# A change to a kernel

A Trainium2 kernel in raw Bass. Each change is traced through the code before it is run; then its result is given, and at the end why.

## The inputs

From the reference program:

~~~python
kernel_name = 'mk_adaln_d1_jaxref_r4_cf4cc1'
~~~

The reference program's inputs, by name, type and shape:

~~~text
L0_attn_x: float32 [4, 2048, 256]
L0_attn_Wq: float32 [256, 256]
L0_attn_Wk: float32 [256, 256]
L0_attn_Wv: float32 [256, 256]
L0_attn_Wo: float32 [256, 256]
L0_ffn_norm_gamma: float32 [256]
L0_ffn_slot_norm_gamma: float32 [256]
L0_ffn_slot_embeds: float32 [8, 128, 256]
L0_ffn_w1: float32 [8, 256, 1024]
L0_ffn_b1: float32 [8, 1024]
L0_ffn_w2: float32 [8, 1024, 256]
L0_ffn_b2: float32 [8, 256]
L0_c: float32 [4, 256]
L0_wmod: float32 [256, 1536]
~~~

## The kernel

This version passes the check below. Parts that the changes do not touch are left out, as marked.

~~~python
import concourse.bass as bass
from concourse import mybir
from contextlib import ExitStack
import numpy as np
B, T, D = 4, 2048, 256
H, HD = 16, 16
P = 128
NT = T // P
NC = 4
CH = T // NC
KD = D // P
E, S, HID = 8, 128, 1024
# ... lines 13 to 19 left out
NMX = 3
NST = 3
# ... lines 22 to 25 left out
HG = 4
NG = H // HG
# ... lines 28 to 33 left out
FIRST_STEP = [STEPS.index((k, 0)) for k in range(NK)]
LAST_STEP = [FIRST_STEP[k] + steps_of_chunk(k) - 1 for k in range(NK)]
def diagonal(s):
    k, j = STEPS[s]
    return max(j - 4 * (k % NC), -1)
UNITS = []
for _s in range(NSTEP):
    _r = max(diagonal(_s), 0)
    _n = {0: 1, 1: 1, 2: 2, 3: 4}[_r]
    UNITS += [(_s, _h, _n, CH - _r * P) for _h in range(0, HG, _n)]
SU = len(UNITS)
FIRST_UNIT = [[u[0] for u in UNITS].index(s) for s in range(NSTEP)]
# ... lines 46 to 53 stand in the diff
            for r in range(4):
                yield k, h, "full", r, kc
ROWS_BEHIND = 4
MAXES = []
for _k in range(NK):
    _of = list(max_units_of_chunk(_k))
    if _k:
        _of.insert(ROWS_BEHIND, (_k - 1, 0, "rows", 0, 0))
# ... lines 62 to 67 stand in the diff
FIRST_WITH_MAXES = 7
EARLY = FIRST_MAX[2]
def early_by(n):
    return EARLY * (n + 1 - FIRST_WITH_MAXES) // (NT - FIRST_WITH_MAXES)
def blocks_in_tile(n):
    return range(early_by(n - 1), min(early_by(n), early_by(n - 1) + E // 2)) if n >= FIRST_WITH_MAXES else range(0)
FIRST_EARLY = ROWS_AT[0] + 1
def early_of(b):
    return EARLY if b else FIRST_EARLY
def values_by(b, i):
    return EARLY + 2 * (i + 1) + i // 2 if b else FIRST_EARLY
def max_pace(b):
    behind = 8
    goals = [(0, values_by(b, 7))] + [(FIRST_UNIT[FIRST_STEP[k]], min(MU, ROWS_AT[k] + behind)) for k in range(1, NK - 1)]
    goals.append((FIRST_UNIT[FIRST_STEP[NK - 1]] - behind, MU))
    corners = [goals[0]]
    while corners[-1] != goals[-1]:
# ... lines 85 to 89 left out
    return out + [MU] * (SU - len(out))
MAXES_BY = [max_pace(b) for b in range(B)]
# ... lines 92 to 104 left out
QU = 2 * NC
HIDDEN_BANK = [6, 0]
BESIDE = [("turn", 0, 0), ("turn", 0, 1), ("turn", 1, 0), ("turn", 1, 1),
# ... lines 108 to 112 left out
def bank_beside(x):
    return NST + x % NMX
PROJ_BANK = [bank_beside(BESIDE.index(("project", i // 2, i % 2))) for i in range(6)] + [6, 7]
RSETS = 5
SETS_OF_BATCH = [5, 3, 3, 3]
def set_of(b, i):
    return i % SETS_OF_BATCH[b]
def set_parked(b, i):
    before = [(d, j) for d in range(b + 1) for j in range(QU) if d < b or j <= i]
    return 32 * sum(set_of(d, j) == set_of(b, i) for d, j in before)
def adaln_block(nc, x, Wq, Wk, Wv, Wo, norm_gamma, slot_gamma, slot_embeds, w1, b1, w2, b2, cond, wmod,
# ... lines 124 to 126 left out
    x1_park = nc.dram_tensor("x1_park", (B, P, NT * D), f32, kind="Internal").ap()
    q_park = nc.dram_tensor("q_parts", (PROWS, H, T), bf16, kind="Internal").ap()
    k_park = nc.dram_tensor("k_parts", (PROWS + PARTS, H, T), bf16, kind="Internal").ap()
    negc_park = nc.dram_tensor("negated_token_maxima", (NT, P), f32, kind="Internal").ap()
    mod_park = nc.dram_tensor("modulation", (B, 4 * D), f32, kind="Internal").ap()
    nc.disable_value_cache = True
    ctx = ExitStack()
    with ctx:
        def sb(name, shape, dt=f32):
            return ctx.enter_context(nc.sbuf_tensor(name, shape, dt))
        def sem(name):
            return ctx.enter_context(nc.semaphore(name))
# ... lines 139 to 146 left out
        identb = sb("identb", [P, P], bf16)
        maskTb = sb("maskTb", [P, HG, P], bf16)
        maskb = sb("maskb", [P, 4, P], bf16)
# ... lines 150 to 154 left out
        veps = sb("veps", [P, NT])
        neghalf = sb("neghalf", [P, NT])
        stats = sb("stats", [P, NT, 6])
        mv = sb("mv", [P, NT, 2])
        rstd = sb("rstd", [P, NT])
        ssq = sb("ssq", [P, NT])
        rnorm = sb("rnorm", [P, NT])
        pm = sb("pm", [P, 2, HG, 4, 5])
        negm = sb("negm", [P, HG, 4])
        negr = sb("negr", [P, HG, 4])
        negp = sb("negp", [P, HG, PARTS, 4], bf16)
        nrow = sb("nrow", [PARTS * HG * 4, 3, P], bf16)
        rden = sb("rden", [P, 4, HG])
        negc = sb("negc", [P, NT])
        negcT = sb("negcT", [NT, P])
# ... lines 170 to 174 left out
        diag = sb("diag", [P, 4, P])
        table = sb("table", [P, 2, T])
        R1 = sb("R1", [P, 16384])
        R2 = sb("R2", [P, 16384])
        R3 = sb("R3", [P, 4104])
        R4 = sb("R4", [P, 4096])
        def view(r, a, n, dt=f32):
            v = r[:, a:a + n]
            return v if dt == f32 else v.bitcast(dt)
        kst = [view(R1, 8192 * i, 4096, bf16).rearrange("p (h t) -> p h t", h=HG) for i in range(2)]
# ... lines 185 to 190 stand in the diff
        xh = view(R4, 0, 4096).rearrange("p (t d) -> p t d", d=D)
        hT = view(R1, 8192, 4096).rearrange("p (k t) -> p k t", k=KD)
        rope = [view(R4, 0, 2048), view(R4, 2048, 2048), view(R3, 0, 2048), view(R2, 14336, 2048), view(R1, 14336, 2048)]
        rope_prod = [v.rearrange("p (n t) -> p n t", t=CH) for v in rope]
        rope_out = [v[:, 0:1024] for v in rope]
        rope_part = [[v[:, 1024 + 512 * j:1536 + 512 * j].bitcast(bf16) for j in range(2)] for v in rope]
        rope_rest = [v[:, 0:512].bitcast(bf16) for v in rope]
        rope_parts = [v[:, 1024:2048].bitcast(bf16).rearrange("p (x t) -> p x t", t=CH) for v in rope]
        OT = view(R3, 0, 4096).rearrange("p (k t) -> p k t", k=KD)
        xn = otok
        xnT = OT
        squares = [view(R2, 14336 + 1024 * i, 1024).rearrange("p (r d) -> p r d", d=D) for i in range(2)]
        L = view(R1, 0, 16384).rearrange("p (n m) -> p n m", m=M)
        diags = [diag[:, :, :], wogT[:, :, :].rearrange("p k (a t) -> p (k a) t", t=P)]
        EcT = view(R2, 0, 16384).rearrange("p (e t) -> p e t", e=E)
        negcb = view(R3, 0, 2048)
        negMb = view(R3, 2048, 1024)
        rdb = view(R3, 3072, 1024)
        slotsT = view(R3, 0, 2048).rearrange("p (k m) -> p k m", k=KD)
        eo = view(R3, 2048, E * (D + 1)).rearrange("p (e d) -> p e d", e=E)
        NR = 3
        w1s = [view(R1, 4096 * i, 2048).rearrange("p (k h) -> p k h", k=KD) for i in range(NR)]
        w2s = [view(R1, 4096 * i + 2048, 2048).rearrange("p (j d) -> p j d", j=JH) for i in range(NR)]
        b2b = view(R1, 12288, 2048).rearrange("p (e d) -> p e d", e=E)
        hTe = [view(R1, 14336 + 1024 * i, 1024).rearrange("p (j s) -> p j s", j=JH) for i in range(2)]
        x1 = view(R1, 12288, 4096).rearrange("p (t d) -> p t d", d=D)
        pw = view(R2, 0, 2048).rearrange("p (w r d) -> p w r d", w=4, r=2)
        pse = view(R3, 2048, 2048).rearrange("p (e d) -> p e d", e=E)
        wmod_sb = view(R2, 4096, 3072).rearrange("p (k n) -> p k n", k=KD)
        psg = view(R2, 13824, 256)
        pb1 = view(R2, 7424, 128)
        pc = view(R2, 7552, 256)
        pmaskT = view(R2, 7808, 128)
        psq = view(R2, 7936, 256)
        psquares = view(R2, 6144, 1024, bf16).rearrange("p (e d) -> p e d", e=E)
        pmask = view(R2, 3072, 512)
        pones = view(R2, 2048, 1024, bf16)
        mrow = view(R1, 12288, 1024).rearrange("p (n d) -> p n d", d=D)
        gate_sign = view(R1, 13312, 512).rearrange("p (n d) -> p n d", d=D)
        gate_mag = view(R1, 13824, 512).rearrange("p (n d) -> p n d", d=D)
        ps = ctx.enter_context(nc.psum_tensor("ps", [P, 8, 512], f32))
# ... lines 232 to 266 left out
        s_p0 = sem("first_part_ready")
        s_r2 = sem("first_rest_ready")
        s_p1 = sem("second_part_ready")
        s_p2 = [sem(f"third_part_ready_{n}") for n in "qk"]
        s_pk = [sem(f"parts_parked{i}") for i in range(RSETS)]
        s_ldf = [sem(f"first_group_loaded{c}") for c in range(NC)]
        s_v = sem("v_in_psum")
        s_vf = sem("v_evacuated")
        s_vone = sem("value_ones_preset")
        s_ld = [sem(f"group_loaded{i}") for i in range(2)]
# ... lines 277 to 282 stand in the diff
        s_pvq = sem("step_weighted")
        s_ev = sem("chunk_evacuated")
        s_ot = sem("output_transposed")
        s_on = sem("chunk_output_ready")
        s_wog = sem("gated_projection_ready")
        s_xr = sem("residual_loaded")
        s_pj = sem("projection_in_psum")
        s_x1 = sem("x1_ready")
        s_var = sem("ln2_variances_ready")
        s_sd = sem("ln2_deviations_ready")
# ... lines 293 to 339 left out
        def load_group(eng, g, tokens, loaded):
            heads = slice(HG * g, HG * g + HG)
# ... lines 342 to 355 left out
        def _(sp):
# ... lines 357 to 370 left out
            def qkv_transfers(b):
                for c in range(NC):
                    tokens = slice(c * CH, (c + 1) * CH)
                    for qk in range(2):
# ... lines 375 to 377 left out
                        sp.wait_ge(s_p1, b * QU + i + 1)
                        sp.dma_start(park[:, first:first + 4, tokens], rope_parts[set_of(b, i)]).then_inc(s_pk[set_of(b, i)], 16)
                        sp.wait_ge(s_p2[qk], b * NC + c + 1)
                        sp.dma_start(park[:, third:third + 2, tokens],
                                     rope_rest[set_of(b, i)].rearrange("p (x t) -> p x t", t=CH)).then_inc(s_pk[set_of(b, i)], 16)
                    if c == 0:
                        sp.wait_ge(s_ones, 16)
                        if b:
                            sp.wait_ge(s_y, b * E)
                    for i in (2 * c, 2 * c + 1):
                        sp.wait_ge(s_pk[set_of(b, i)], set_parked(b, i))
                    load_group(sp, 0, tokens, s_ldf[c])
            qkv_transfers(0)
# ... lines 391 to 397 stand in the diff
                for k in range(NK):
                    load_bias(k)
                    if k == 13:
                        sp.wait_ge(s_st, b * SU + (LAST_UNIT_OF_CHUNK[3 * NC - 1] + 1))
                        sp.dma_start(xres, x[b].rearrange("(t p) d -> p t d", p=P)).then_inc(s_xr, 16)
                    if b == 0 and k == 1:
                        sp.wait_ge(s_mrow, 1)
                        sp.dma_start(mod_park, mrow[0:B, :, :].rearrange("p n d -> p (n d)")).then_inc(s_mpark, 16)
                        sp.wait_ge(s_mpark, 16)
                    if k == (0 if b else 1):
                        sp.wait_ge(s_o, b * NT) if b else None
# ... lines 409 to 446 left out
        def _(pe):
            mm, tr = nc.tensor.matmul, nc.tensor.transpose
# ... lines 449 to 461 left out
            for i, q in enumerate((0, 1, 6, 7, 2, 3, 8, 9)):
                for f in range(KD):
                    last = mm(ps[:, 4, P + i * B:P + i * B + B], wmod_sb[:, f, q * P:(q + 1) * P], siluT[:, f, :],
# ... lines 465 to 474 left out
            def project(b, i):
# ... lines 476 to 478 left out
                if c:
                    pe.wait_ge(s_rab, b * QU + i - 1)
                elif b and qk:
                    pe.wait_ge(s_eo, b * E)
                elif b == 0 and qk:
                    pe.wait_ge(s_mod, 1)
                for f in range(2):
                    for k in range(KD):
                        last = mm(ps[:, 2 + 2 * qk + f, :], wqkT[:, k, 2 * qk + f, :],
                                  hT[:, k, c * CH:(c + 1) * CH], start=k == 0, stop=k == 1)
                last.then_inc(s_qk, 1)
            def max_unit(b, m):
                k, h, kind, r, kc = MAXES[m]
                g, c = divmod(k, NC)
                bank = NST + m % NMX
                if m == FIRST_MAX[k]:
                    if g == 0:
                        if c == 0:
                            pe.wait_ge(s_rab, (b + 1) * QU)
                            pe.wait_ge(s_id, 1)
# ... lines 499 to 505 stand in the diff
                    return kst[g % 2][0:KROWS, h, i * P:(i + n) * P]
                if kind == "rows":
                    pe.wait_ge(s_nm, b * NK + (k + 1))
# ... lines 509 to 519 stand in the diff
                elif kind == "even":
                    last = mm(ps[:, bank, 0:2 * P], qt(4 * c + 2), kt(4 * c, 2), start=True, stop=True)
                else:
                    last = mm(ps[:, bank, :], qt(4 * c + r), kt(4 * kc, 4), start=True, stop=True)
                last.then_inc(s_mx, 1)
            def combine(b, n):
                if n == 0:
                    pe.wait_ge(s_eo, b * E + E)
                    pe.wait_ge(s_ec, b * E + E)
                    if b + 1 < B:
                        pe.wait_ge(s_te, (b + 1) * 8 + 8)
                else:
                    pe.wait_ge(s_o, b * NT + n - 1)
                for e in range(E):
                    last = mm(ps[:, 6 + n % 2, 0:D + 1], EcT[:, e, n * P:(n + 1) * P], eo[:, e, :],
# ... lines 535 to 537 left out
                    elif b + 1 < B and e % 2 == 0 and e // 2 < len(blocks_in_tile(n)):
# ... lines 539 to 541 left out
            def values(b, i):
                if i >= 2:
                    pe.wait_ge(s_vf, b * 8 + i - 1)
                elif i == 0:
                    if b:
                        pe.wait_ge(s_o, b * NT)
                    else:
                        pe.wait_ge(s_mrc, 1)
                for r in range(2):
                    t = 2 * i + r
                    for k in range(KD):
                        last = mm(ps[:, 6 + i % 2, r * D:(r + 1) * D], hT[:, k, t * P:(t + 1) * P], wvT[:, k, :],
# ... lines 554 to 566 left out
            for n, bank in ((0, 6), (1, 0)):
                for f in range(KD):
                    last = mm(ps[0:B, bank, :], siluT[:, f, :], wmod_sb[:, f, (n + 1) * 512:(n + 2) * 512],
                              start=f == 0, stop=f == 1)
            last.then_inc(s_modp, 1)
            for i in range(3, QU):
                project(0, i)
                if i < QU - 1:
                    values(0, 2 * (i - 3))
                    values(0, 2 * (i - 3) + 1)
            for m in range(early_of(0)):
                max_unit(0, m)
            for b in range(B):
                def score_unit(u):
# ... lines 581 to 585 left out
                    if u >= NST:
                        pe.wait_ge(s_ex, b * SU + (u + 1 - NST))
                    bank = ps[:, u % NST, :]
                    for i in range(n):
                        last = mm(bank[:, i * w:(i + 1) * w], kst[g % 2][0:BROWS, h0 + i, j * P:(j + 1) * P],
                                  qst[g % 2][0:BROWS, h0 + i, (c + 1) * CH - w:(c + 1) * CH],
                                  start=i == 0, stop=True, skip_group_check=True)
                    if diagonal(s) >= 0:
                        last = mm(bank[:, 0:n * w].rearrange("p (n w) -> p n w", n=n)[:, :, 0:P], identb[:, :],
                                  maskTb[:, 0:n, :], start=False, stop=True, skip_group_check=True)
                    last.then_inc(s_st, 1)
                def weigh(s):
# ... lines 598 to 606 left out
                    for h in range(HG):
                        last = mm(ps[32 * h:32 * h + VC, 6, CH - w:CH], vall[:, j, HG * g + h, :], Eb[s % ESLOTS][:, h, 0:w],
                                  start=j == 0, stop=True, skip_group_check=True)
# ... lines 610 to 626 left out
                m = early_of(b)
                for i in range(8):
                    if b:
                        values(b, i)
                    while m < values_by(b, i):
# ... lines 632 to 635 left out
                mm(ps[:, 6, :], zerosb[:, :], maskb[:, :, :].rearrange("p r t -> p (r t)"), start=True, stop=True)
                def turn_output(c, k, bank):
                    pe.wait_ge(s_on, b * NK + 3 * NC + 1 + c)
                    for r in range(4):
                        last = tr(ps[:, bank, r * P:(r + 1) * P], otok[:, 4 * c + r, k * P:(k + 1) * P], ident[:, :])
                    last.then_inc(s_otp, 1)
                def output_projection(i):
                    pe.wait_ge(s_ote, b * 8 + 2 * (i // 2) + 2)
                    for r in range(2):
                        t = 2 * i + r
                        for k in range(KD):
                            last = mm(ps[:, PROJ_BANK[i], r * D:(r + 1) * D], OT[:, k, t * P:(t + 1) * P], wogT[:, k, :],
                                      start=k == 0, stop=k == 1)
                    last.then_inc(s_pj, 1)
                def turn_norm(c, k, bank):
                    pe.wait_ge(s_nx, b * 4 + c + 1)
                    for r in range(4):
                        last = tr(ps[:, bank, r * P:(r + 1) * P], xres[:, 4 * c + r, k * P:(k + 1) * P], ident[:, :])
# ... lines 654 to 660 stand in the diff
                        if kind == "turn":
                            pe.wait_ge(s_ote, b * 8 + 2 * c + i + 1)
                        elif kind == "project":
                            pe.wait_ge(s_x1, b * 8 + 2 * c + i + 1)
                        else:
                            pe.wait_ge(s_xte, b * 8 + 2 * c + i + 1)
                    kind, c, i = BESIDE[x]
                    if kind == "turn":
                        turn_output(c, i, bank_beside(x))
                    elif kind == "project":
# ... lines 671 to 673 left out
                for u in range(SU):
                    while m < MAXES_BY[b][u]:
# ... lines 676 to 685 left out
                    if u in BESIDE_AT:
                        beside(BESIDE_AT.index(u))
# ... lines 688 to 690 left out
                def logits(n):
# ... lines 692 to 695 left out
                    elif n == 0:
# ... lines 697 to 699 left out
                    for mh in range(2):
                        for k in range(KD):
                            last = mm(ps[:, 4 - 2 * (n % 2) + mh, :], xnT[:, k, n * P:(n + 1) * P],
                                      snT[:, k, mh * 512:(mh + 1) * 512], start=k == 0, stop=k == 1)
                    last.then_inc(s_L, 1)
                def turn_logits(v):
# ... lines 706 to 709 left out
                    elif v == 0:
# ... lines 711 to 723 left out
                for n in range(3, NT):
# ... lines 725 to 733 left out
                def broadcast(i):
                    if i == 2:
                        pe.wait_ge(s_Lm, b * NT + NT)
# ... lines 737 to 740 left out
                    if i == 2:
                        tr(ps[0:NT, 4, 0:P], negc[:, :], ident[:, :]).then_inc(s_bc, 1)
                    else:
                        mm(ps[:, 4 + i % 2, :], ones[:, :], diags[i in (1, 4)].rearrange("p r t -> p (r t)"),
# ... lines 745 to 748 left out
                for n in range(NT):
# ... lines 750 to 752 left out
                    for i in range(4):
                        k, mh = (i % 2, i // 2) if n == NT - 1 else (i // 2, i % 2)
                        last = mm(ps[:, 2 * k + mh, :], xn[:, n, k * P:(k + 1) * P], L[:, n, mh * 512:(mh + 1) * 512],
                                  start=n == 0, stop=n == NT - 1)
                        if n == NT - 1 and i == 1:
# ... lines 758 to 764 left out
                def hidden(e):
# ... lines 766 to 770 left out
                    for j in range(JH):
                        for k in range(KD):
                            last = mm(ps[:, HIDDEN_BANK[e % 2] + j // 4, (j % 4) * P:(j % 4 + 1) * P],
# ... lines 774 to 776 left out
                def expert_out(e):
# ... lines 778 to 781 left out
                    for j in range(JH):
                        last = mm(ps[:, 4 + e % 2, 0:D], hTe[e % 2][:, j, :], w2s[e % NR][:, j, :],
# ... lines 784 to 787 left out
                for e in range(E):
                    if e + 1 < E:
                        hidden(e + 1)
                    elif b + 1 < B:
                        turn_xhat(b + 1, 0)
                    expert_out(e)
                if b + 1 < B:
# ... lines 795 to 799 left out
                    for i in range(2, QU):
# ... lines 801 to 803 left out
                    for n in range(QU - 2, NT):
                        combine(b, n)
                        m += len(blocks_in_tile(n))
                        while m < early_by(n):
                            max_unit(b + 1, m)
                            m += 1
                else:
                    for n in range(NT):
                        combine(b, n)
        @block.scalar
        def _(act):
# ... lines 815 to 823 left out
            for w in range(2):
                for k in range(KD):
                    last = nc.scalar.copy(wqkT[:, k, 2 * w:2 * w + 2, :].rearrange("p r t -> p (r t)"),
# ... lines 827 to 829 left out
            nc.scalar.copy(siluT[:, :, :].rearrange("p k b -> p (k b)"), ps[:, 4, 0:KD * B]).then_inc(s_pe_, 1)
# ... lines 831 to 835 left out
            def parts(b, i):
                qk = i % 2
                act.wait_ge(s_rr, b * QU + i + 1)
                nc.scalar.copy(rope_part[set_of(b, i)][qk], rope_out[set_of(b, i)]).then_inc(s_p0, 1)
                act.wait_ge(s_r2, b * QU + i + 1)
                nc.scalar.copy(rope_part[set_of(b, i)][1 - qk], rope_out[set_of(b, i)]).then_inc(s_p1, 1)
            act.wait_ge(s_mod, 1)
            for c in range(NC):
                modulated(0, c)
            def values(b, i):
# ... lines 846 to 851 stand in the diff
                    act.wait_ge(s_pt, 3)
                    for w, dst in ((0, wvT), (1, woT)):
                        for k in range(KD):
                            nc.scalar.copy(dst[:, k, :], ps[:, w, k * 256:(k + 1) * 256])
                    nc.scalar.copy(b1T[:, :], ps[:, 7, 0:E * JH + KD]).then_inc(s_pe_, 1)
                elif i == 1:
                    act.wait_ge(s_modp, 2)
                    nc.scalar.copy(mrow[0:B, 0:2, :].rearrange("p n d -> p (n d)"), ps[0:B, 6, :])
                    nc.scalar.copy(mrow[0:B, 2:4, :].rearrange("p n d -> p (n d)"), ps[0:B, 0, :]).then_inc(s_mrc, 1)
# ... lines 861 to 880 stand in the diff
                    A(Eb[s % ESLOTS][:, h0:h0 + n, 0:w], ps[:, u % NST, 0:n * w].rearrange("p (n w) -> p n w", n=n),
                      ACT.Exp, scale=SCALE).then_inc(s_ex, 1)
                    if u == LAST_UNIT_OF_CHUNK[1]:
                        act.wait_ge(s_out, b * 16 * NC) if b else None
                        for i in range(QU - SETS_OF_BATCH[b], QU):
                            act.wait_ge(s_pk[set_of(b, i)], set_parked(b, i))
                        act.wait_ge(s_mpark, 16)
                        load_group(act, 1, slice(0, T), s_ld[1])
                    for g in range(2, NG):
                        if u == LAST_UNIT_OF_CHUNK[NC * (g - 1) - 1]:
# ... lines 891 to 908 left out
                for k in range(KD):
                    act.wait_ge(s_otp, b * 8 + 7 + k)
                    nc.scalar.copy(OT[:, k, 3 * CH:4 * CH], ps[:, k, :]).then_inc(s_ote, 1)
                logits_tile(1)
                logits_tile(2)
                def turned_logits(v):
                    act.wait_ge(s_lt, b * 32 + v + 1)
                    c, e = divmod(v, E)
                    nc.scalar.copy(EcT[:, e, c * CH:(c + 1) * CH], ps[:, 6 + v % 2, :]).then_inc(s_ltc, 1)
                for n in range(3, NT):
# ... lines 919 to 932 left out
                def broadcast(i):
                    act.wait_ge(s_bc, b * 5 + i + 1)
                    if i == 2:
                        nc.scalar.copy(negcT[:, :], ps[0:NT, 4, 0:P]).then_inc(s_be, 1)
                    else:
                        dst = negMb[:, i * 512:(i + 1) * 512] if i < 2 else rdb[:, (i - 3) * 512:(i - 2) * 512]
                        nc.scalar.copy(dst, ps[:, 4 + i % 2, :]).then_inc(s_be, 1)
# ... lines 940 to 942 left out
                for n in range(NT):
# ... lines 944 to 973 left out
                                 bias=b1T[:, e * JH + j:e * JH + j + 1])
                    last.then_inc(s_g, 1)
                    if e == 3:
                        for i in range(E // 2, E):
                            combine_exponential(i)
                ob = out[b].rearrange("(t p) d -> p t d", p=P)
                def store(c):
                    act.wait_ge(s_o, b * 16 + 4 * c + 4)
                    act.dma_start(ob[:, 4 * c:4 * c + 4, :], x1[:, 4 * c:4 * c + 4, :]).then_inc(s_out, 16)
                if b + 1 < B:
# ... lines 984 to 995 stand in the diff
        @block.gpsimd
        def _(pool):
            G = nc.gpsimd
            G.memset(pones[0:PARTS * H, :], 1.0).then_inc(s_one, 1)
            G.memset(zerosb[:, :], 0.0).then_inc(s_zero, 1)
            G.memset(ones[:, :], 1.0).then_inc(s_zero, 1)
            G.memset(neghalf[:, :], -0.5).then_inc(s_half, 1)
            def third_part(b, i):
                pool.wait_ge(s_p1, b * QU + i + 1)
                G.tensor_tensor(out=rope_rest[set_of(b, i)], in0=rope_out[set_of(b, i)], in1=rope_part[set_of(b, i)][1 - i % 2],
                                op=ALU.subtract).then_inc(s_p2[i % 2], 1)
            def rotate(b, i):
                pool.wait_ge(s_rab, b * QU + i + 1)
                v = rope_prod[set_of(b, i)]
                G.tensor_tensor(out=v[:, 0, :], in0=v[:, 0, :], in1=v[:, 3, :], op=ALU.subtract)
                G.tensor_tensor(out=v[:, 1, :], in0=v[:, 1, :], in1=v[:, 2, :], op=ALU.add).then_inc(s_rr, 1)
            def rope_units(b):
                for i in range(QU):
                    rotate(b, i)
                    if i and (b or i % 2):
# ... lines 1016 to 1021 stand in the diff
            pool.wait_ge(s_half, 1)
            for c in range(NC):
                pool.wait_ge(s_var1, c + 1)
                at = slice(4 * c, 4 * c + 4)
                G.tensor_tensor(out=rstd[:, at], in0=veps[:, at], in1=neghalf[:, at], op=ALU.pow).then_inc(s_sd1, 1)
# ... lines 1027 to 1037 stand in the diff
                    G.tensor_tensor(out=rstd[:, at], in0=veps[:, at], in1=neghalf[:, at], op=ALU.pow).then_inc(s_sd, 1)
                def shifted(c):
                    pool.wait_ge(s_h0, b * 4 + c + 1)
                    v = xn[:, 4 * c:4 * c + 4, :]
                    G.tensor_tensor(out=v, in0=v, in1=modb[:, 1:2, :].to_broadcast([P, 4, D]),
                                    op=ALU.add).then_inc(s_h1, 1)
                def inverse_norm(c):
                    pool.wait_ge(s_sq, b * 4 + c + 1)
                    at = slice(4 * c, 4 * c + 4)
                    G.tensor_tensor(out=rnorm[:, at], in0=ssq[:, at], in1=neghalf[:, at], op=ALU.pow).then_inc(s_rn, 1)
# ... lines 1048 to 1059 left out
                for c in range(NC):
                    pool.wait_ge(s_rn, b * 4 + c + 1)
                    v = xn[:, 4 * c:4 * c + 4, :]
                    G.tensor_tensor(out=v, in0=v, in1=rnorm[:, 4 * c:4 * c + 4].unsqueeze(2).to_broadcast([P, 4, D]),
# ... lines 1064 to 1066 left out
                for n in range(2, NT, 3):
                    pool.wait_ge(s_Lm, b * NT + n + 1)
                    G.tensor_tensor(out=L[:, n, :], in0=L[:, n, :], in1=negMb, op=ALU.add).then_inc(s_edg, 1)
# ... lines 1070 to 1073 left out
        def _(dve):
# ... lines 1075 to 1080 left out
            V.memset(pm[:, :, :, :, :], LOWEST)
            dve.wait_ge(s_w, 32)
            V.tensor_copy(identb[:, :], ident[:, :])
            dve.wait_ge(s_silu_e, 1)
            link(V.tensor_scalar(psq[0:B, :], psq[0:B, :], 1.0, None, ALU.add))
# ... lines 1086 to 1098 left out
            def ln1_statistics(b, c):
                dve.wait_ge(s_x[c], (b + 1) * 16)
                statistics(xh, c)
                if b == 0:
                    V.tensor_scalar(veps[:, 4 * c:4 * c + 4], mv[:, 4 * c:4 * c + 4, 1], LN_EPS, None, ALU.add).then_inc(s_var1, 1)
                elif c == NC - 1:
                    V.tensor_scalar(veps[:, :], mv[:, :, 1], LN_EPS, None, ALU.add).then_inc(s_var1, 1)
# ... lines 1106 to 1110 left out
            def products(b, i):
                c, qk = divmod(i, 2)
                dve.wait_ge(s_qk, b * QU + i + 1)
                if i == 1:
                    dve.wait_ge(s_tp, b * 8 + 8)
                elif i >= SETS_OF_BATCH[b]:
                    dve.wait_ge(s_pk[set_of(b, i)], set_parked(b, i - SETS_OF_BATCH[b]))
                cs = table[:, :, c * CH:(c + 1) * CH]
                v = rope_prod[set_of(b, i)]
# ... lines 1120 to 1122 left out
                last.then_inc(s_rab, 1)
            def remainder(b, i):
                dve.wait_ge(s_p0, b * QU + i + 1)
                V.tensor_tensor(out=rope_out[set_of(b, i)], in0=rope_out[set_of(b, i)], in1=rope_part[set_of(b, i)][i % 2],
                                op=ALU.subtract).then_inc(s_r2, 1)
            def third_of_k(c):
                i = 2 * c + 1
                dve.wait_ge(s_p1, i + 1)
                V.tensor_tensor(out=rope_rest[set_of(0, i)], in0=rope_out[set_of(0, i)], in1=rope_part[set_of(0, i)][0],
                                op=ALU.subtract).then_inc(s_p2[1], 1)
# ... lines 1133 to 1138 stand in the diff
                    dve.wait_ge(s_mx, b * MU + (m + 1))
                    V.tensor_copy(nrow[:, k % 3, :], ps[0:PARTS * HG * 4, bank, 0:P // 2].bitcast(bf16)).then_inc(s_mxf, 1)
                    return
# ... lines 1142 to 1150 stand in the diff
                    last = mx(of[:, 2, 1:2], ps[:, bank, 0:2 * P])
# ... lines 1152 to 1161 stand in the diff
                V.tensor_copy(negp[:, :, 0, :], negm[:, :, :]).then_inc(s_own_nm, 1)
                dve.wait_ge(s_own_nm, at + 2)
                V.tensor_tensor(out=negr[:, :, :], in0=negm[:, :, :], in1=negp[:, :, 0, :], op=ALU.subtract).then_inc(s_own_nm, 1)
                dve.wait_ge(s_own_nm, at + 3)
                V.tensor_copy(negp[:, :, 1, :], negr[:, :, :]).then_inc(s_own_nm, 1)
                dve.wait_ge(s_own_nm, at + 4)
                V.tensor_tensor(out=negp[:, :, 2, :], in0=negr[:, :, :], in1=negp[:, :, 1, :], op=ALU.subtract).then_inc(s_nm, 1)
            ln1_statistics(0, 0)
            for c in range(1, NC):
                ln1_statistics(0, c)
# ... lines 1172 to 1175 left out
            V.tensor_scalar(modcol[:, 4:8, :].rearrange("p q b -> p (q b)"), ps[:, 4, P + 4 * B:P + 8 * B], 1.0, None, ALU.add
                            ).then_inc(s_mod, 1)
            dve.wait_ge(s_tab, 32)
            products(0, 0)
            products(0, 1)
            remainder(0, 0)
            for i in range(2, QU):
                products(0, i)
                remainder(0, i - 1)
                if i % 2:
                    third_of_k(i // 2 - 1)
            remainder(0, QU - 1)
            third_of_k(NC - 1)
# ... lines 1189 to 1195 stand in the diff
            V.tensor_scalar(gamcol[:, :], b1T[:, E * JH:E * JH + KD], float(D) ** 0.5, None, ALU.mult)
            dve.wait_ge(s_pss, 1)
            V.tensor_scalar(ssq[:, 0:E], ssq[:, 0:E], 1e-24, None, ALU.max).then_inc(s_psm, 1)
            def gates_of_modulation():
                dve.wait_ge(s_mrc, 1)
                V.tensor_scalar(mrow[0:B, 2, :], mrow[0:B, 2, :], 1.0, None, ALU.add)
                gates, sign, mag = mrow[0:B, 0:4:3, :], gate_sign[0:B, :, :], gate_mag[0:B, :, :]
                link(V.tensor_scalar(sign, gates, 0.0, 2.0, ALU.is_ge, ALU.mult))
                link(V.scalar_tensor_tensor(out=mag, in0=gates, scalar=-1.0, in1=gates, op0=ALU.mult, op1=ALU.max))
                link(V.tensor_scalar(mag, mag, 0.25, None, ALU.max))
                V.scalar_tensor_tensor(out=gates, in0=sign, scalar=-1.0, in1=mag, op0=ALU.add, op1=ALU.mult).then_inc(s_mrow, 1)
# ... lines 1207 to 1214 left out
            for b in range(B):
                def gather(k):
                    g, c = divmod(k, NC)
                    if k == 0:
                        for i in range(QU - SETS_OF_BATCH[b], QU):
                            dve.wait_ge(s_pk[set_of(b, i)], set_parked(b, i))
                    dve.wait_ge(s_ot, b * NK + (k + 1))
                    src = ps[:, 7, :].rearrange("p (t h i) -> p t h i", t=4, h=HG)
                    V.reciprocal(rden[:, :, :], src[:, :, :, HD]).then_inc(s_own_rd, 1)
                    dve.wait_ge(s_own_rd, b * NK + (k + 1))
                    V.tensor_tensor(out=otok[:, 4 * c:4 * c + 4, HG * HD * g:HG * HD * (g + 1)].rearrange("p t (h d) -> p t h d", h=HG),
                                    in0=src[:, :, :, 0:HD], in1=rden[:, :, :].unsqueeze(3).to_broadcast([P, 4, HG, HD]),
                                    op=ALU.mult).then_inc(s_on, 1)
                def turned(c, k):
                    dve.wait_ge(s_otp, b * 8 + 2 * c + k + 1)
                    V.tensor_copy(OT[:, k, c * CH:(c + 1) * CH], ps[:, bank_beside(BESIDE.index(("turn", c, k))), :]
                                  ).then_inc(s_ote, 1)
                def residual(c):
                    if c == 0:
                        dve.wait_ge(s_xr, b * 16 + 16)
                    for i in (2 * c, 2 * c + 1):
                        dve.wait_ge(s_pj, b * 8 + i + 1)
                        v = xres[:, 2 * i:2 * i + 2, :].rearrange("p t d -> p (t d)")
                        V.tensor_tensor(out=v, in0=ps[:, PROJ_BANK[i], :], in1=v, op=ALU.add).then_inc(s_x1, 1)
                def ln2_statistics(c):
                    dve.wait_ge(s_x1, b * 8 + 2 * c + 2)
                    statistics(xres, c)
                    V.tensor_scalar(veps[:, 4 * c:4 * c + 4], mv[:, 4 * c:4 * c + 4, 1], LN_EPS, None, ALU.add).then_inc(s_var, 1)
# ... lines 1243 to 1252 left out
                def modulated(c):
                    for k in range(KD):
                        dve.wait_ge(s_xtp, b * 8 + 2 * c + k + 1)
                        V.tensor_scalar(xnT[:, k, c * CH:(c + 1) * CH], ps[:, bank_beside(BESIDE.index(("norm", c, k))), :],
                                        modcol[:, 6 + k, b:b + 1], modcol[:, 2 + k, b:b + 1], ALU.mult, ALU.add).then_inc(s_xte, 1)
# ... lines 1258 to 1265 left out
                m = early_of(b)
                while m < values_by(b, 7):
                    reduce_unit(b, m)
                    m += 1
                for u in range(SU):
                    while m < MAXES_BY[b][u]:
# ... lines 1272 to 1317 left out
                for n in range(NT):
                    if n < NT - late:
# ... lines 1320 to 1335 left out
                for n in range(NT - late, NT):
                    token_max(n)
                dve.wait_ge(s_be, b * 5 + 2)
                for n in range(NT):
                    if n % 3 != 2:
                        V.tensor_tensor(out=L[:, n, :], in0=L[:, n, :], in1=negMb, op=ALU.add).then_inc(s_eds, 1)
                    if n >= 8:
# ... lines 1343 to 1346 left out
                        V.tensor_tensor(out=EcT[:, e, :], in0=EcT[:, e, :], in1=negcb, op=ALU.add).then_inc(s_lsub, 1)
                link(V.tensor_tensor(out=dsum[:, :], in0=dsum2[:, :, 0], in1=dsum2[:, :, 1], op=ALU.add))
# ... lines 1349 to 1362 left out
                def expert_bias(e):
                    dve.wait_ge(s_y, b * 8 + e + 1)
                    V.tensor_tensor(out=eo[:, e, 0:D], in0=ps[:, 4 + e % 2, 0:D], in1=b2b[:, e, :], op=ALU.add).then_inc(s_eo, 1)
                dve.wait_ge(s_b2, b * 16 + 16)
                for e in range(E):
                    if b + 1 < B:
# ... lines 1369 to 1371 left out
                        elif e == 4:
# ... lines 1373 to 1375 left out
                tmp = [diag[:, 0:2, :].rearrange("p r t -> p (r t)"), diag[:, 2:4, :].rearrange("p r t -> p (r t)")]
                def out_tile(n):
# ... lines 1378 to 1380 left out
                    bank = 6 + n % 2
                    link(V.reciprocal(rcd[:, n % 2:n % 2 + 1], ps[:, bank, D:D + 1]))
                    link(V.scalar_tensor_tensor(out=tmp[n % 2], in0=ps[:, bank, 0:D], scalar=rcd[:, n % 2:n % 2 + 1],
                                                in1=modb[:, 3, :], op0=ALU.mult, op1=ALU.mult))
                    V.tensor_tensor(out=x1[:, n, :], in0=x1[:, n, :], in1=tmp[n % 2], op=ALU.add).then_inc(s_o, 1)
                if b + 1 < B:
# ... lines 1387 to 1389 left out
                    for i in range(2, QU):
# ... lines 1391 to 1394 left out
                    for n in range(QU - 2, NT):
# ... lines 1396 to 1398 left out
                        if n == QU - 1:
                            remainder(b + 1, QU - 1)
                        m = max(early_by(n - 1), 0) + len(blocks_in_tile(n))
                        while m < early_by(n):
                            reduce_unit(b + 1, m)
                            m += 1
                else:
                    for n in range(NT):
# ... lines 1407 to 1418 left out
def kernel(**inputs):
# ... lines 1420 to 1427 left out
    for name, a in given.items():
        arrays[f"in_{name}_dram"] = a
        args.append(nc.dram_tensor(f"in_{name}_dram", a.shape, _mybir.dt.from_np(a.dtype), kind="ExternalInput").ap())
    args.append(nc.dram_tensor("out_0_dram", (B, T, D), _mybir.dt.float32, kind="ExternalOutput").ap())
# ... lines 1432 to 1434 left out
~~~

## The check

Each version is built for the chip and then run in the instruction-level simulator with its race detector on. The run must end, and the outputs must be finite and agree with the reference within bounds. A version can fail by a data race, a semaphore race, a deadlock, NaN or inf, wrong values, a read of memory that it has not written, or a refusal by the build. The simulator fills memory that was never written with NaN and refuses most reads of bytes that still belong to an earlier tile.

## Change 1, to the kernel above

~~~diff
--- before.py
+++ after.py
@@ -46,8 +46,10 @@
 LAST_UNIT = [FIRST_UNIT[s + 1] - 1 if s + 1 < NSTEP else SU - 1 for s in range(NSTEP)]
 def max_units_of_chunk(k):
     c = k % NC
+    yield k, 0, "diag", 0, 0
     for h in range(HG):
-        yield k, h, "diag", 0, 0
+        if h + 1 < HG:
+            yield k, h + 1, "diag", 0, 0
         yield k, h, "odd", 0, 0
         yield k, h, "even", 0, 0
         for kc in range(c):
@@ -62,6 +64,13 @@
     MAXES += _of
 MAXES.append((NK - 1, 0, "rows", 0, 0))
 MU = len(MAXES)
+DIAGONALS = [m for m in range(MU) if MAXES[m][2] == "diag"]
+ND = len(DIAGONALS)
+DU = MU - ND
+def diagonals_to(m):
+    return sum(d <= m for d in DIAGONALS)
+def others_to(m):
+    return m + 1 - diagonals_to(m)
 ROWS_AT = [next(m for m, x in enumerate(MAXES) if x[0] == k and x[2] == "rows") for k in range(NK)]
 LAST_MAX = [max(m for m, x in enumerate(MAXES) if x[0] == k and x[2] != "rows") for k in range(NK)]
 FIRST_MAX = [next(m for m, x in enumerate(MAXES) if x[0] == k) for k in range(NK)]
@@ -185,6 +194,7 @@
         qst = [view(R1, 8192 * i + 4096, 4096, bf16).rearrange("p (h t) -> p h t", h=HG) for i in range(2)]
         Eb = [view(R2, 2048 * i, 2048).rearrange("p (h t) -> p h t", h=HG) for i in range(ESLOTS)]
         vall = view(R2, 8192, NT * H * VC).rearrange("p (t h c) -> p t h c", t=NT, h=H)
+        mdiag = [view(R3, 1024 * i, 1024).rearrange("p (h r t) -> p h r t", h=2, r=4) for i in range(2)]
         outT = [view(R2, 12800 + 512 * i, 512) for i in range(2)]
         otok = view(R4, 0, 4096).rearrange("p (t d) -> p t d", d=D)
         xres = view(R1, 4096, 4096).rearrange("p (t d) -> p t d", d=D)
@@ -277,6 +287,9 @@
         s_bias = [sem(f"max_rows_loaded{i}") for i in range(3)]
         s_mx = sem("max_block_in_psum")
         s_mxf = sem("max_block_reduced")
+        s_dgc = sem("diagonal_block_copied")
+        s_dga = sem("diagonal_block_masked")
+        s_dgm = sem("two_heads_diagonals_reduced")
         s_nm = sem("negmax_parts_ready")
         s_st = sem("score_unit_in_psum")
         s_ex = sem("exponentials_ready")
@@ -391,7 +404,7 @@
             for b in range(B):
                 def load_bias(k):
                     g, c = divmod(k, NC)
-                    sp.wait_ge(s_mxf, b * MU + (ROWS_AT[k] + 1 + NMX))
+                    sp.wait_ge(s_mxf, b * DU + others_to(ROWS_AT[k]))
                     for h in range(HG):
                         sp.dma_start(qst[g % 2][KROWS:BROWS, h, c * CH:(c + 1) * CH],
                                      nrow[4 * PARTS * h:4 * PARTS * (h + 1), k % 3, :]).then_inc(s_bias[k % 3], 16)
@@ -499,7 +512,11 @@
                         pe.wait_ge(s_ldf[c], (b + 1) * 112)
                     elif c == 0:
                         pe.wait_ge(s_ld[g % 2], (b * LOAD_USES[g % 2] + (g + 1) // 2) * 112)
-                pe.wait_ge(s_mxf, b * MU + (m + 1))
+                if m >= NMX:
+                    if m - NMX in DIAGONALS:
+                        pe.wait_ge(s_dgc, b * ND + diagonals_to(m - NMX))
+                    else:
+                        pe.wait_ge(s_mxf, b * DU + others_to(m - NMX))
                 def qt(i):
                     return qst[g % 2][0:KROWS, h, i * P:(i + 1) * P]
                 def kt(i, n):
@@ -509,11 +526,8 @@
                     last = tr(ps[0:PARTS * HG * 4, bank, 0:P // 2].bitcast(bf16),
                               negp[:, :, :, :].rearrange("p h s t -> p (h s t)"), identb[:, :])
                 elif kind == "diag":
-                    mm(ps[:, bank, :], identb[:, :], maskb[:, :, :].rearrange("p r t -> p (r t)"),
-                       start=True, stop=True)
                     for i in range(4):
-                        last = mm(ps[:, bank, i * P:(i + 1) * P], qt(4 * c + i), kt(4 * c + i, 1),
-                                  start=False, stop=True, skip_group_check=True)
+                        last = mm(ps[:, bank, i * P:(i + 1) * P], qt(4 * c + i), kt(4 * c + i, 1), start=True, stop=True)
                 elif kind == "odd":
                     mm(ps[:, bank, 0:P], qt(4 * c + 1), kt(4 * c, 1), start=True, stop=True)
                     last = mm(ps[:, bank, P:4 * P], qt(4 * c + 3), kt(4 * c, 3), start=True, stop=True)
@@ -654,7 +668,7 @@
                     last.then_inc(s_xtp, 1)
                 def beside(x):
                     if x == 0:
-                        pe.wait_ge(s_mxf, (b + 1) * MU + NMX)
+                        pe.wait_ge(s_mxf, (b + 1) * DU)
                         pe.wait_ge(s_wog, b + 1)
                     elif x >= NMX:
                         kind, c, i = BESIDE[x - NMX]
@@ -846,6 +860,16 @@
                 act.wait_ge(s_v, b * 8 + i + 1)
                 nc.scalar.copy(vall[:, 2 * i:2 * i + 2, :, 0:HD],
                                ps[:, 6 + i % 2, :].rearrange("p (t h d) -> p t h d", t=2, h=H)).then_inc(s_vf, 1)
+            def copied_diagonal(b, m):
+                if MAXES[m][2] != "diag":
+                    return
+                i = DIAGONALS.index(m)
+                if i == 0:
+                    act.wait_ge(s_pk[2], set_parked(b, max(j for j in range(QU) if set_of(b, j) == 2)))
+                if i >= 4:
+                    act.wait_ge(s_dgm, b * ND // 2 + i // 2 - 1)
+                act.wait_ge(s_mx, b * MU + m + 1)
+                nc.scalar.copy(mdiag[i // 2 % 2][:, i % 2, :, :].rearrange("p r t -> p (r t)"), ps[:, NST + m % NMX, :]).then_inc(s_dgc, 1)
             for i in range(QU):
                 parts(0, i)
                 if i == 0:
@@ -861,20 +885,29 @@
                 elif i < 6:
                     values(0, 2 * (i - 2))
                     values(0, 2 * (i - 2) + 1)
+            for m in range(early_of(0)):
+                copied_diagonal(0, m)
             act.wait_ge(s_w3, 32)
             for e in range(E):
                 last = A(psquares[:, e, :], pse[:, e, :], ACT.Square, accum_out=ssq[:, e:e + 1])
             last.then_inc(s_pss, 1)
             for b in range(B):
-                if b:
-                    for i in range(8):
+                m = early_of(b)
+                for i in range(8):
+                    if b:
                         values(b, i)
+                    while m < values_by(b, i):
+                        copied_diagonal(b, m)
+                        m += 1
                 def evacuate(k):
                     act.wait_ge(s_pvq, b * NSTEP + (LAST_STEP[k] + 1))
                     if k >= 2:
                         act.wait_ge(s_ot, b * NK + (k - 1))
                     nc.scalar.copy(outT[k % 2], ps[:, 6, :]).then_inc(s_ev, 1)
                 for u, (s, h0, n, w) in enumerate(UNITS):
+                    while m < MAXES_BY[b][u]:
+                        copied_diagonal(b, m)
+                        m += 1
                     if u == FIRST_UNIT[s] and s >= ESLOTS:
                         act.wait_ge(s_pvq, b * NSTEP + (s + 1 - ESLOTS))
                     act.wait_ge(s_st, b * SU + (u + 1))
@@ -984,12 +1017,17 @@
                     act.wait_ge(s_y, b * E + 6)
                     for c in range(NC):
                         modulated(b + 1, c)
-                    for i in range(QU):
+                    for i in range(QU - 1):
                         parts(b + 1, i)
                         if i == 5:
                             store(0)
-                    for c in range(1, NC):
-                        store(c)
+                    for n in range(FIRST_WITH_MAXES, NT):
+                        for m in range(early_by(n - 1) if n > FIRST_WITH_MAXES else 0, early_by(n)):
+                            copied_diagonal(b + 1, m)
+                        if n == FIRST_WITH_MAXES:
+                            parts(b + 1, QU - 1)
+                        if n % 4 == 3:
+                            store(n // 4)
                 else:
                     for c in range(NC):
                         store(c)
@@ -1016,6 +1054,13 @@
                         third_part(b, i - 1)
                 if b:
                     third_part(b, QU - 1)
+            def masked_diagonal(b, m):
+                if MAXES[m][2] != "diag":
+                    return
+                i = DIAGONALS.index(m)
+                v = mdiag[i // 2 % 2][:, i % 2, :, :]
+                pool.wait_ge(s_dgc, b * ND + i + 1)
+                G.tensor_tensor(out=v, in0=v, in1=maskb[:, :, :], op=ALU.add).then_inc(s_dga, 1)
             def ln1_deviation(b):
                 pool.wait_ge(s_var1, b + NC)
                 G.tensor_tensor(out=rstd[:, :], in0=veps[:, :], in1=neghalf[:, :], op=ALU.pow).then_inc(s_sd1, 1)
@@ -1027,11 +1072,17 @@
             rope_units(0)
             for b in range(B):
                 if b:
+                    for m in range(EARLY):
+                        masked_diagonal(b, m)
                     pool.wait_ge(s_cm, b * NT)
                 G.memset(vall[:, :, :, HD:VC], 1.0).then_inc(s_vone, 1)
                 if b == 0:
+                    for m in range(early_of(0)):
+                        masked_diagonal(0, m)
                     pool.wait_ge(s_psm, 1)
                     G.tensor_tensor(out=rnorm[:, 0:E], in0=ssq[:, 0:E], in1=neghalf[:, 0:E], op=ALU.pow).then_inc(s_psd, 1)
+                for m in range(early_of(b), MU):
+                    masked_diagonal(b, m)
                 def ln2_deviation(c):
                     pool.wait_ge(s_var, b * 4 + c + 1)
                     at = slice(4 * c, 4 * c + 4)
@@ -1133,6 +1184,8 @@
             def reduce_unit(b, m):
                 k, h, kind, r, kc = MAXES[m]
                 bank = NST + m % NMX
+                if kind == "diag":
+                    return
                 if kind == "rows":
                     if k >= 3:
                         dve.wait_ge(s_bias[k % 3], (b * BIAS_USES[k % 3] + k // 3) * 64)
@@ -1142,9 +1195,7 @@
                 of = pm[:, k % 2, h]
                 dve.wait_ge(s_mx, b * MU + (m + 1))
                 mx = lambda o, i: V.tensor_reduce(o, i, AX.X, ALU.max)
-                if kind == "diag":
-                    last = mx(of[:, :, 0], ps[:, bank, :].rearrange("p (r t) -> p r t", t=P))
-                elif kind == "odd":
+                if kind == "odd":
                     mx(of[:, 1, 1:2], ps[:, bank, 0:P])
                     last = mx(of[:, 3, 1:2], ps[:, bank, P:4 * P])
                 elif kind == "even":
@@ -1152,10 +1203,15 @@
                 else:
                     last = mx(of[:, r, 2 + kc:3 + kc], ps[:, bank, :])
                 last.then_inc(s_mxf, 1)
+                if (kind, h) == ("even", 1) or m in LAST_MAX:
+                    i = 2 * k + (m in LAST_MAX)
+                    dve.wait_ge(s_dga, b * ND + 2 * i + 2)
+                    mx(pm[:, k % 2, 2 * (i % 2):2 * (i % 2) + 2, :, 0], mdiag[i % 2]).then_inc(s_dgm, 1)
                 if m in LAST_MAX:
                     negmax(b, k)
             def negmax(b, k):
-                dve.wait_ge(s_mxf, b * MU + (LAST_MAX[k] + 1 + NMX))
+                dve.wait_ge(s_mxf, b * DU + others_to(LAST_MAX[k]))
+                dve.wait_ge(s_dgm, b * ND // 2 + 2 * (k + 1))
                 V.tensor_reduce(negm[:, :, :], pm[:, k % 2, :, :, 0:2 + k % NC], AX.X, ALU.max, negate=True).then_inc(s_own_nm, 1)
                 at = 4 * (b * NK + k)
                 dve.wait_ge(s_own_nm, at + 1)
@@ -1189,7 +1245,6 @@
             dve.wait_ge(s_w2, 96)
             V.tensor_copy(maskb[:, :, :].rearrange("p r t -> p (r t)"), pmask)
             V.tensor_copy(maskTb[:, :, :], pmaskT.unsqueeze(1).to_broadcast([P, HG, P])).then_inc(s_id, 1)
-            V.sem_inc(s_mxf, NMX)
             for m in range(early_of(0)):
                 reduce_unit(0, m)
             dve.wait_ge(s_pe_, 3)
~~~

### Trace

1. The diff in order.
- `max_units_of_chunk`: the "diag" unit of heads 1 to 3 is issued one head early.
- New `DIAGONALS`, `ND`, `DU`, `diagonals_to`, `others_to`.
- `mdiag`: two buffers of 1024 fp32 words in R3, words 0 to 2047.
- New semaphores `s_dgc`, `s_dga`, `s_dgm`.
- `load_bias`, `beside(0)` and `negmax` count `s_mxf` by `DU`.
- `max_unit` waits on the consumer of unit m-3. The diag unit loses its mask matmul and uses four `start=True` matmuls.
- ScalarE gains `copied_diagonal`, with `parts(b+1, 7)` and the stores rearranged. GpSimd gains `masked_diagonal`.
- VectorE returns at "diag", reduces two heads from `mdiag`, and drops `V.sem_inc(s_mxf, NMX)`.

2. Unit order. Chunk 0: m0 d0, m1 d1, m2 odd0, m3 even0, m4 d2, m5 odd1, m6 even1, m7 d3, m8 odd2, m9 even2, m10 odd3, m11 even3. Chunk 1 starts at 12: d0, d1, odd0, even0, rows(0) at 16, full 17-20, d2 at 21, odd1 22, even1 23, full 24-27, d3 at 28, odd2 and even2, full 31-34, odd3 35, even3 36, full 37-40. So `FIRST_MAX[2]` is 41, `EARLY` is 41, and `FIRST_EARLY` is 17. These sizes match the old order, because each chunk yields the same number of units. `ND` is 16*4 = 64.

3. Bank reuse, banks 3 to 5. m3 reuses bank 3, and m0 is a diagonal, so the wait is `s_dgc >= 1`. m5 waits `s_mxf >= others_to(2) = 1`. m7 waits `s_dgc >= diagonals_to(4) = 3`. rows at m16 waits for m13, diagonal number 6. Each count names the exact consumer. Is m < 3 unguarded? m0 waits `s_rab >= (b+1)*QU`, which VectorE raises after reading the last projection banks, and m1 and m2 follow on the in-order matmul queue. The projections themselves use banks 2 to 5, so older users precede them.

4. Does the diag unit still give right PSUM data? Per the Trainium skill's PSUM page, `first_mm` clears bits over the bank, not data. The four matmuls write disjoint 128-column ranges and nothing accumulates, so all 512 values stand.

5. `mdiag` slot counts. Diagonal i = 4k+h goes to buffer h//2, half h%2. VectorE after even1 uses i = 2k, waits `s_dga >= 4k+2`, reads `mdiag[0]` and writes pm heads 0:2. At `LAST_MAX[k]` i = 2k+1, the wait is 4k+4, buffer 1, heads 2:4. Overwrite: diagonal 4 waits `s_dgm >= 1` and diagonal 6 waits `s_dgm >= 2`, the previous users of those buffers. Last chunk: diagonal 60 waits 29, which is chunk 14's first pair. The per-batch increment is 32 = ND//2. These agree.

6. Who else owns R3 words 0 to 2047? `rope[2]`, `OT`/`xnT`, `negcb` and `slotsT`. Batch 0: set 2 holds i = 2 and 7, so the first copy waits `s_pk[2] >= 64`, both parkings. Batch 1: set 2 holds 2 and 5, and the wait is `set_parked(1, 5)`. The rope writes of that batch already follow the `slotsT` readers. `eo` and `pse` begin at word 2048. `OT` is first written through beside units. `beside(0)` waits `(b+1)*DU`, and the last rows unit follows `negmax(15)`, which waits for all 32 pair reductions. The region is therefore free.

7. Mask operand. GpSimd reads `maskb` after `s_dgc`; that comes from ScalarE after `s_mx`, after the matmul queue's `s_id` wait, which follows the `maskb` copy. All its operands are in SBUF, so the ban on GpSimd touching PSUM is respected, and fp32 plus bf16 is added in the engine's fp32 path. ScalarE does the PSUM read. Shapes are [P,4,P] on each side.

8. VectorE ordering. `negmax` waits for `others_to(LAST_MAX[k])`, including its own last reduction, and `s_dgm >= 2(k+1)`, so column 0 of pm has landed despite the missing same-engine read-after-write guarantee. Removing the preset of 3 is matched in `load_bias`, `beside` and `negmax`, each lacking `NMX`.

9. Can the tail of batch b lock? `early_by(7)` = 41//9 = 4. ScalarE copies m0 and m1 before `parts(b+1, 7)`, while VectorE's `remainder(b+1, 7)` waits for that part. m0 and m1 need no reduction, and m3 needs only the copy of m0. The first copy needs set 2 parked through i=5. Parts 0 to 6 precede it on ScalarE, and GpSimd runs `third_part(5)` before `rotate(7)`. No cycle. n=8 covers m4 to m8; even1 at m6 needs two masks, which GpSimd gives after `third_part(7)`, and ScalarE has finished part 7 by then. n=9 reaches m12, whose copy needs the pair reduced at m6. n=15 ends at 41, equal to `early_of(b)`.

10. Stores. `store(0)` stays at i=5. n = 7, 11, 15 give stores 1, 2, 3, waiting for 8, 12, 16 tiles. Store 1 waits for tile 7, whose combine can pass m3 because both copies are already made. The total of four increments is kept.

11. Batch 0 start. ScalarE copies diagonals with m < 17 before `s_w3`. GpSimd masks the same range before `s_psm`, and VectorE reduces chunk 0's four before it raises `s_psm`. rows(0) at m16 needs four masks, all within range. In later batches GpSimd masks all the diagonals of the 41 early units before waiting `s_cm`; chunk 1's diagonals end at m28, so none is stranded.

12. Main loop. Could ScalarE, now waiting for `s_mx` before unit u's exponential, close a cycle? The matmul queue's max units at u also come first in its loop, and need copies only from steps up to u. ScalarE's `s_pvq` wait at `FIRST_UNIT[s]` asks for weighing s-`ESLOTS`. Where weighings, evacuations and gathers sit (lines 676-685, 891-908, 1272 on) is left out; the printed lines show no cycle. Group 1's load is issued after `LAST_UNIT_OF_CHUNK[1]`, while the goals put chunk 4's units near chunk 3, and the matmul queue already needed that load before its own score unit.

13. Weighing. No printed step fails. The riskiest access is ScalarE's write of `mdiag` over rope set 2 and earlier pairs, closed by `act.wait_ge(s_pk[2], ...)` and `act.wait_ge(s_dgm, b * ND // 2 + i // 2 - 1)`. The remaining doubt is a cycle through unseen placement in the unit loop. The forecast is a pass.

Verdict before the run: it passes the check (chance of passing: 77 in 100).

### Result

The version passed the check. It also gave the right result on a Trainium2 chip.

## Why change 1 passed

A near version deadlocked:

~~~text
DeadlockException: Deadlock detected!
simulate(): machine quiescent with 64 timeline(s) still parked — deadlock:
  core 0 I-22077: parked on SemWait { wait: SyncWait { sync_type: semaphore, id: 138, ant_name: Some("first_rest_ready"), wait_mode: sem_ge_imm, wait_value: Some(16), wait_reg: None }, receive_overhead_ns: 8 }
  core 0 I-27986: parked on SemWait { wait: SyncWait { sync_type: semaphore, id: 139, ant_name: Some("second_part_ready"), wait_mode: sem_ge_imm, wait_value: Some(16), wait_reg: None }, receive_overhead_ns: 35 }
[cut]
~~~

From that version to this one:

~~~diff
--- before.py
+++ after.py
@@ -1018,11 +1018,13 @@
                     for c in range(NC):
                         modulated(b + 1, c)
-                    for i in range(QU):
+                    for i in range(QU - 1):
                         parts(b + 1, i)
                         if i == 5:
                             store(0)
-                    for n in range(QU - 2, NT):
-                        for m in range(early_by(n - 1) if n > FIRST_WITH_MAXES else 0, early_by(n) if n >= FIRST_WITH_MAXES else 0):
+                    for n in range(FIRST_WITH_MAXES, NT):
+                        for m in range(early_by(n - 1) if n > FIRST_WITH_MAXES else 0, early_by(n)):
                             copied_diagonal(b + 1, m)
+                        if n == FIRST_WITH_MAXES:
+                            parts(b + 1, QU - 1)
                         if n % 4 == 3:
                             store(n // 4)
~~~

The easiest place to break is the tail of a batch, where ScalarE must serve both the last rope part and the diagonal copies. `early_by(7)` = 41 * 1 // 9 = 4, so `blocks_in_tile(7)` is m0 to m3, issued inside `combine(b, 7)` (the call is in left-out lines, so likely). m3 reuses m0's bank, and m0 is a diagonal: `pe.wait_ge(s_dgc, b * ND + diagonals_to(m - NMX))`. The combine of tile 7 cannot finish before ScalarE copies m0. VectorE runs `remainder(b + 1, QU - 1)` only in its n = 7 trip, likely behind `out_tile(7)`.

The near version called `parts(b + 1, 7)` before any copy. That closes a cycle: part 7 waits `s_r2`, the remainder waits for tile 7, tile 7's combine waits for m3, and m3 waits for the copy of m0. The message fits: "first_rest_ready" at 16 is ScalarE's wait for batch 1, i = 7 (8 + 7 + 1), and "second_part_ready" at 16 is a wait for that same part, which both `third_part` and `qkv_transfers` make; the message does not say which of them is parked. It does not print the `s_dgc` waiter.

Here m0 and m1 are copied first, and `if n == FIRST_WITH_MAXES:` then runs `parts(b + 1, QU - 1)`. The deciding rule comes from the code: each engine's program order and these waits.

The trace in hindsight. The forecast was right. Step 9 decided it: the copies of m0 and m1 precede `parts(b+1, 7)`, m3 needs only m0's copy, and tile 7's combine can then pass. Recounted: `early_by(8)` = 9 and `early_by(9)` = 13, so the trips cover m4 to m8 and m9 to m12, as stated. The result settles step 12's doubt about a cycle through the left-out unit-loop lines; that step also took from the printed `goals` that chunk 4's units fall near chunk 3, though the lines that turn the goals into a pace are left out. Step 9 rested on left-out lines too, for the place of tile 7's output on VectorE and of the max units inside the combine.

To carry over. When a bank's release moves to an engine that also has older work in its stream, check that the release comes before any of that engine's waits which, through the other engines, need the bank's next user to finish.
